# A change to a kernel

A Trainium2 kernel in raw Bass. Each change is traced through the code before it is run; then its result is given, and at the end why.

## The inputs

From the reference program:

~~~python
kernel_name = 'mk_seq_preln_d2_jaxref_r4_95ff60'
~~~

The reference program's inputs, by name, type and shape:

~~~text
L0_attn_x: float32 [4, 1024, 256]
L0_attn_Wq: float32 [512, 256]
L0_attn_Wkv_down: float32 [64, 256]
L0_attn_Wk_up: float32 [512, 64]
L0_attn_Wv_up: float32 [512, 64]
L0_attn_Wo: float32 [256, 512]
L0_ffn_w1_w: float32 [1024, 256]
L0_ffn_w1_s: float32 [1024]
L0_ffn_w2_w: float32 [1024, 256]
L0_ffn_w2_s: float32 [1024]
L0_ffn_h1_w: float32 [1024, 1024]
L0_ffn_h1_s: float32 [1024]
L0_ffn_h2_w: float32 [1024, 1024]
L0_ffn_h2_s: float32 [1024]
L0_ffn_w3_w: float32 [256, 1024]
L0_ffn_w3_s: float32 [256]
L1_attn_wq: float32 [256, 256]
L1_attn_wk: float32 [256, 256]
L1_attn_wv: float32 [256, 256]
L1_attn_wo: float32 [256, 256]
L1_ffn_w_gate: int32 [768, 256]
L1_ffn_w_up: int32 [768, 256]
L1_ffn_w_down: int32 [256, 768]
~~~

## The kernel

This version passes the check below. Parts that the changes do not touch are left out, as marked.

~~~python
from contextlib import ExitStack
import numpy as np
import concourse.bass as bass
from concourse import mybir
F32 = mybir.dt.float32
F32R = mybir.dt.float32r
I32 = mybir.dt.int32
ALU = mybir.AluOpType
ACT = mybir.ActivationFunctionType
AX = mybir.AxisListType
B, T, D = 4, 1024, 256
NT = T // 128
# ... lines 13 to 17 left out
    def sb(self, name, shape, dt=F32):
        return self.ctx.enter_context(self.nc.sbuf_tensor(f"{self.tag}_{name}", shape, dt))
    def ps(self, name, shape):
        return self.ctx.enter_context(self.nc.psum_tensor(f"{self.tag}_{name}", shape, F32))
    def sem(self, name):
        self.sems.append(self.nc.alloc_semaphore(f"s_{self.tag}_{name}"))
        return self.sems[-1]
# ... lines 25 to 30 left out
        self.eng, self.passed = eng, {}
    def wait_ge(self, sem, value):
        if self.passed.get(sem, 0) < value:
            self.passed[sem] = value
            self.eng.wait_ge(sem, value)
    def wait_free(self, ring, key):
        for sem, value in ring.freed(key):
            self.wait_ge(sem, value)
class Ring:
    def __init__(self, place, name, n, order, double=()):
        self.n, self.at, self.full_at, self.freed_by = n, {}, {}, {}
# ... lines 42 to 44 left out
        for key in order:
            first, width = place_at % n, 2 if key[0] in double else 1
# ... lines 47 to 55 left out
    def slot(self, key):
        return self.at[key]
    def full(self, key):
        return self.full_sems[self.at[key]]
    def free(self, key):
        return self.free_sems[self.at[key]]
    def filled(self, key):
        return self.full(key), self.full_at[key]
    def emptied(self, key):
        return self.free(key), self.full_at[key]
    def freed(self, key):
        return [self.emptied(k) for k in self.freed_by[key]]
def f32(ap):
    return ap.bitcast(F32)
def mm(pe, out, lhsT, rhs, start=True, stop=True):
    return pe.eng.matmul(out, lhsT, rhs, start=start, stop=stop, skip_group_check=True)
def products(pe, out, terms):
    for i, (w, x) in enumerate(terms):
        ins = mm(pe, out, w, x, i == 0, i == len(terms) - 1)
# ... lines 75 to 77 left out
class Norm:
    def __init__(self, p, n, banks, ring):
        self.n, self.banks, self.ring = n, banks, ring
        self.halves = n // 4
        self.x = p.sb("ln_x", [128, n, D])
        self.stat = p.sb("ln_stat", [128, n, 6])
# ... lines 84 to 102 stand in the diff
        dve.wait_ge(self.s_stat, self.n * i + hi)
        for t in range(lo, hi):
            dve.eng.bn_aggr(self.mv[:, t, :], self.stat[:, t, :]).then_inc(self.s_aggr)
    def eps(self, dve, i):
        dve.wait_ge(self.s_aggr, self.n * (i + 1))
        dve.wait_ge(self.s_pow, i)
# ... lines 109 to 111 left out
    def power(self, pool, i):
        pool.wait_ge(self.s_half, 1)
        pool.wait_ge(self.s_ve, i + 1)
        pool.wait_ge(self.s_scaled, self.n * i)
        pool.eng.tensor_tensor(self.rstd[:, :], self.ve[:, :], self.minus_half[:, :], ALU.pow).then_inc(self.s_pow)
    def scale(self, dve, i, lo, hi):
        dve.wait_ge(self.s_pow, i + 1)
# ... lines 119 to 124 stand in the diff
        pe.wait_free(self.ring, key)
        pe.wait_ge(self.s_scaled, self.n * i + 4 * half + 4)
        for k in range(4):
            ins = pe.eng.transpose(bank[:, 128 * k:128 * k + 128], self.x[:, 4 * half + k, 128 * f:128 * f + 128], ident)
        ins.then_inc(self.ring.full(key))
# ... lines 130 to 133 left out
        key = ("turn", i, f, half)
# ... lines 135 to 138 left out
    def turn_dve(self, dve, i, f, half):
        key = ("turn", i, f, half)
        cols = slice(512 * half, 512 * half + 512)
        dve.wait_ge(self.s_hi, self.turns(i, f, half))
        dve.eng.tensor_tensor(self.lo[:, f, cols], self.banks[self.ring.slot(key)][:, :], f32(self.hi[:, f, cols]),
                              ALU.subtract).then_inc(self.ring.free(key))
def attention_a(nc, x_in, x_out, weights, c_ident, scratch):
    NH, NG, NP, AHEAD = 2, 4, 6, 6
    SCALE = 64 ** -0.5
    UB = 2 * NG
    NU = B * UB
# ... lines 150 to 161 stand in the diff
    def latent_at(u, j):
        return u // UB + 1 if u // UB + 1 < B and (u % UB, j) == (6, 0) else None
# ... lines 164 to 183 stand in the diff
            n = 2 * (m + AHEAD)
            out += [("max", n), ("max", n + 1)] if n < STEPS else []
            out += [("out", *pending)] if pending else []
            pending = out_at(u, j)
            out += [("q", query_at(u, j))] if query_at(u, j) else []
            out += [("latent", latent_at(u, j), half) for half in range(2)] if latent_at(u, j) else []
# ... lines 190 to 197 stand in the diff
        psS = [p.ps(f"S{i}", [128, 2, 512]) for i in range(2)]
        psO = p.ps("O", [128, 512])
        psX = p.ps("X", [128, 3, 512])
        X = Ring(p, "x", 3, x_order(), double=("max",))
        norm = Norm(p, NT, [psX[:, i, :] for i in range(3)], X)
        Kh, Kl = [[p.sb(f"K{j}{i}", [128, T], F32R) for i in range(2)] for j in "hl"]
        Qh, Ql = [[p.sb(f"Q{j}{i}", [128, 512], F32R) for i in range(3)] for j in "hl"]
        M = [p.sb(f"M{i}", [128, 512], F32R) for i in range(3)]
        spread = p.sb("spread", [128, 128], F32R)
        ones = p.sb("ones", [128, 64])
        V = [p.sb(f"V{i}", [128, NT, 64]) for i in range(2)]
        P = [p.sb(f"P{i}", [128, NH, 512]) for i in range(NP)]
        wkd = [p.sb(f"wkd{i}", [128, 2, 128], F32R) for i in range(2)]
        wq = [p.sb(f"wq{i}", [128, 2, 512], F32R) for i in range(2)]
# ... lines 212 to 220 stand in the diff
        xres = [p.sb(f"xres{i}", [128, 256]) for i in range(4)]
        s_ident, s_identr, s_fill = p.sem("ident"), p.sem("identr"), p.sem("fill")
        s_raw = [p.sem(f"raw{i}") for i in range(4)]
        s_prod, s_whi, s_wlo = p.sem("prod"), p.sem("whi"), p.sem("wlo")
        s_lathi, s_qhi, s_max = p.sem("lathi"), p.sem("qhi"), p.sem("max")
# ... lines 226 to 240 stand in the diff
            b, r = divmod(u, UB)
            return b, r // 2, r % 2
# ... lines 243 to 275 stand in the diff
                sp.wait_ge(*X.emptied(("sums", u)))
                sp.wait_ge(s_rout, 16 * u)
                for h in range(NH):
                    sp.eng.dma_start(rcol[64 * h:64 * h + 64, :], total[64 * h:64 * h + 1, :]).then_inc(s_total, 16)
            def move_inverse(u):
                sp.wait_ge(s_rcol, u + 1)
                if u >= 2:
                    sp.wait_ge(s_rinv[u % 2], 32 * (u // 2))
                    sp.wait_ge(s_on, u - 1)
                sp.eng.dma_start(scratch[u % 2].rearrange("h (p c) -> (h p) c", c=8), rcol[:, :]).then_inc(s_rout, 16)
                sp.wait_ge(s_rout, 16 * (u + 1))
                for h in range(NH):
                    sp.eng.dma_start(rinv[u % 2][64 * h:64 * h + 64, :], scratch[u % 2][h].partition_broadcast(64)).then_inc(s_rinv[u % 2], 16)
# ... lines 289 to 293 left out
            def store(b, t):
                i = out_index(b, t)
                sp.wait_ge(*X.emptied(("out", b, t)))
# ... lines 297 to 304 stand in the diff
                    load_residual(*out_at(u, j))
                if rows_at(u, j):
# ... lines 307 to 319 stand in the diff
                    load_residual(b, t + 4)
            for i in range(4):
                sp.wait_ge(s_store[i], 16 * B * NT // 4)
        def scalar(eng):
            act = Engine(eng)
            def latent_high(b, half):
                key, cols = ("latent", b, half), slice(512 * half, 512 * half + 512)
# ... lines 327 to 333 stand in the diff
                key = ("q", u)
# ... lines 335 to 341 stand in the diff
                act.wait_ge(*X.filled(key))
                if b >= 2:
                    act.wait_ge(s_pv, NT * UB * (b - 1))
                act.eng.activation(V[b % 2][:, :, :], bank(key).rearrange("p (t n) -> p t n", t=NT), ACT.Copy).then_inc(X.free(key))
            def keep_rows(u):
# ... lines 347 to 350 left out
                act.eng.activation(mrow[u % 2][:, :], bank(key)[0:NH * 4, 0:128], ACT.Copy).then_inc(X.free(key))
            def exponent(n):
                act.wait_ge(s_scores, n + 1)
                if n >= NP:
# ... lines 355 to 361 stand in the diff
                b, g, half = unit(u)
                act.wait_ge(s_pv, NT * (u + 1))
                if b >= 2:
                    act.wait_ge(s_oh, out_index(b - 2, 4 * half + 3) + 1)
                    act.wait_ge(s_ol, out_index(b - 2, 4 * half + 3) + 1)
                act.eng.activation(ON[b % 2][:, g, 512 * half:512 * half + 512], psO[:, :], ACT.Copy).then_inc(s_os)
            def keep_sums(u):
                key = ("sums", u)
                act.wait_ge(*X.filled(key))
                act.wait_ge(s_total, 32 * u)
                act.eng.activation(total[:, :], bank(key), ACT.Copy).then_inc(X.free(key))
            def out_high(b, t):
                i = out_index(b, t)
                act.wait_ge(*scaled(b, t))
                if i >= 2:
                    act.wait_ge(*X.filled(("out", *divmod(i - 2, NT))))
# ... lines 378 to 390 stand in the diff
                latent_high(0, half)
# ... lines 392 to 404 stand in the diff
                    keep_out(u - 1)
# ... lines 406 to 413 left out
                    keep_rows(rows_at(u, j))
# ... lines 415 to 429 stand in the diff
            dve.eng.memset(ones[:, :], 1.0).then_inc(s_fill)
            dve.eng.memset(f32(spread[:, :]), 0.0).then_inc(s_fill)
            for i in range(3):
                dve.eng.memset(f32(M[i][:, :]), 0.0).then_inc(s_fill)
            dve.wait_ge(s_fill, 2)
# ... lines 435 to 446 stand in the diff
                dve.eng.tensor_tensor(Kl[b % 2][:, cols], bank(key), f32(Kh[b % 2][:, cols]), ALU.subtract).then_inc(X.free(key))
            def query_low(u):
                key = ("q", u)
                dve.wait_ge(s_qhi, u + 1)
                dve.eng.tensor_tensor(Ql[u % 3][:, :], bank(key), f32(Qh[u % 3][:, :]), ALU.subtract).then_inc(X.free(key))
# ... lines 452 to 484 stand in the diff
            def invert(u):
                dve.wait_ge(s_total, 32 * (u + 1))
                dve.eng.reciprocal(rcol[:, :], rcol[:, :]).then_inc(s_rcol)
            def out_low(b, t):
                cols = slice(128 * t, 128 * t + 128)
                dve.wait_ge(s_oh, out_index(b, t) + 1)
                dve.eng.tensor_tensor(osp[t % 2][1][:, :, :], ON[b % 2][:, :, cols], f32(osp[t % 2][0][:, :, :]), ALU.subtract).then_inc(s_old)
            def residual(b, t):
                key, i = ("out", b, t), out_index(b, t)
# ... lines 494 to 500 stand in the diff
            for i in range(2):
                for k in range(2):
                    dve.wait_ge(s_whi, 2 + 2 * i + k)
                    to, hi = [w[:, k, :].rearrange("p (g i n) -> p g i n", g=NG, i=2)[:, :, i, :] for w in (wq[1], f32(wq[0]))]
                    dve.eng.tensor_tensor(to, psS[i][:, k, 0:256].rearrange("p (g n) -> p g n", g=NG), hi, ALU.subtract).then_inc(s_wlo)
            for i in range(4):
                norm.turn_dve(dve, 0, i % 2, i // 2)
            for half in range(2):
# ... lines 509 to 519 stand in the diff
            for m, (u, j) in enumerate(turns()):
                for n in (2 * (m + AHEAD), 2 * (m + AHEAD) + 1):
                    if n < STEPS:
# ... lines 523 to 530 left out
                        latent_low(latent_at(u, j), half)
# ... lines 532 to 551 stand in the diff
            norm.fill(pool)
            norm.power(pool, 0)
            def scale_out(u):
                b, g, half = unit(u)
                to = ON[b % 2][:, g, 512 * half:512 * half + 512]
                pool.wait_ge(s_os, u + 1)
                pool.wait_ge(s_rinv[u % 2], 32 * (u // 2 + 1))
# ... lines 559 to 574 stand in the diff
            def out_low(b, t):
                cols = slice(128 * t, 128 * t + 128)
# ... lines 577 to 595 stand in the diff
                key, cols = ("latent", b, half), slice(512 * half, 512 * half + 512)
                pe.wait_free(X, key)
                norm.parts_ready(pe, b, half)
                terms = [x for f in range(2) for x in hilo((wkd[0][:, f, :], wkd[1][:, f, :]), (norm.hi[:, f, cols], norm.lo[:, f, cols]))]
                products(pe, bank(key), terms).then_inc(X.full(key))
            def query(u):
                b, g, half = unit(u)
                key, cols, m = ("q", u), slice(512 * half, 512 * half + 512), slice(128 * g, 128 * g + 128)
                pe.wait_free(X, key)
                norm.parts_ready(pe, b, half)
                terms = [x for f in range(2) for x in hilo((wq[0][:, f, m], wq[1][:, f, m]), (norm.hi[:, f, cols], norm.lo[:, f, cols]))]
                products(pe, bank(key), terms).then_inc(X.full(key))
            def values(b):
# ... lines 609 to 612 left out
                for t in range(NT):
                    terms = [(k[b % 2][0:64, 128 * t:128 * t + 128], identr[0:64, 0:64]) for k in (Kh, Kl)]
                    ins = products(pe, bank(key)[:, 64 * t:64 * t + 64], terms)
                ins.then_inc(X.full(key))
            def maxima(n):
                u, key = n // NT, ("max", n)
                q, kh = divmod(n % NT, 2)
                kt = Kh[u // UB % 2]
# ... lines 621 to 635 stand in the diff
                b, cols = u // UB, slice(128 * t, 128 * t + 128)
                pe.wait_ge(*X.emptied(("q", u)))
                for half in range(2):
                    pe.wait_ge(*X.emptied(("latent", b, half)))
                pe.wait_ge(s_rows[u % 3], 32 * (u // 3 + 1))
                pe.wait_ge(s_exp, n - 1)
                terms = ((Kh[b % 2], cols, Qh[u % 3]), (Kh[b % 2], cols, Ql[u % 3]), (Kl[b % 2], cols, Qh[u % 3]), (spread, slice(0, 128), M[u % 3]))
                for i, (w, c, x) in enumerate(terms):
                    for h in range(NH):
                        rows = slice(64 * h, 64 * h + 64)
                        ins = mm(pe, psS[n % 2][:, h, :], w[rows, c], x[rows, :], i == 0, i == 3)
                ins.then_inc(s_scores)
            def weigh(n):
# ... lines 649 to 652 left out
                if t == 0:
                    pe.wait_ge(s_os, u)
                for h in range(NH):
                    ins = mm(pe, psO[64 * h:64 * h + 64, :], V[b % 2][:, t, :], P[n % NP][:, h, :], t == 0, t == NT - 1)
                ins.then_inc(s_pv)
# ... lines 658 to 666 stand in the diff
                pe.wait_free(X, key)
                pe.wait_ge(s_oh, out_index(b, t) + 1)
                pe.wait_ge(*low_done(b, t))
# ... lines 670 to 681 stand in the diff
                norm.turn_pe(pe, 0, i % 2, i // 2, ident[:, :])
            pe.wait_ge(s_wlo, 1)
            for half in range(2):
                latent(0, half)
            pe.wait_ge(s_wlo, 5)
            for u in range(2):
# ... lines 688 to 705 stand in the diff
                if ahead < STEPS:
# ... lines 707 to 709 left out
                if ahead < STEPS:
# ... lines 711 to 725 left out
                        norm.turn_pe(pe, turn_at(u, j)[0], f, turn_at(u, j)[1], ident[:, :])
# ... lines 727 to 740 stand in the diff
            block.scalar(scalar)
# ... lines 742 to 754 left out
        ins = mm(pe, out, w[0][i], xs[1][i], False, i == n - 1)
    return ins
def ffn_b(nc, x_in, x_out, weights, c_ident):
# ... lines 758 to 774 left out
    with ExitStack() as ctx:
# ... lines 776 to 779 left out
        norm = Norm(p, 4, banks, R)
# ... lines 781 to 789 left out
        s_const, s_raw, s_raw3 = p.sem("const"), p.sem("raw"), p.sem("raw3")
        s_raw_h = {n: [p.sem(f"{n}{c}") for c in range(8)] for n in ("h1_w", "h2_w")}
        s_whi, s_wlo = p.sem("whi"), p.sem("wlo")
        s_hi, s_lo = p.sem("hi"), p.sem("lo")
# ... lines 794 to 834 left out
            def store(block):
                sp.wait_ge(*R.emptied(("back", block, 3)))
                sp.eng.dma_start(tokens(x_out, block), xres[:, :, :]).then_inc(s_store, 16)
# ... lines 838 to 1105 left out
        norm = Norm(p, 4, banks, R)
# ... lines 1107 to 1114 left out
        s_ident, s_raw, s_cast = p.sem("ident"), [p.sem(f"raw{i}") for i in range(3)], p.sem("cast")
        s_whi, s_wlo, s_low = p.sem("whi"), p.sem("wlo"), p.sem("low")
        s_hi, s_lo = p.sem("hi"), p.sem("lo")
# ... lines 1118 to 1124 left out
            def store(block):
                sp.wait_ge(*R.emptied(("down", block, 3)))
                sp.eng.dma_start(tokens(x_out, block), xres[block % 2][:, :, :]).then_inc(s_store[block % 2], 16)
# ... lines 1128 to 1301 left out
def attention_c(nc, x_in, x_out, weights, c_ident, c_rope, scratch):
    NH, NG, NP, LEAD = 4, 4, 2, 10
    SCALE = 16 ** -0.5
    UB = 2 * NG
    NU = B * UB
    STEPS = NU * NT
    OUT_AT = (0, 3, 5, 8, 11, 13, 16, 18)
    TAIL = [(B - 1, t) for t in range(2, NT)]
# ... lines 1310 to 1313 left out
    def norm_at(u, t):
        b, r = divmod(u, UB)
        return (b + 1, t) if b + 1 < B and r == 1 and t < 5 else None
# ... lines 1317 to 1332 left out
    def out_at(u, t):
        b, n = u // UB - 1, 8 * (u % UB) + t
        if b >= 0 and n in OUT_AT:
            return b, OUT_AT.index(n)
        return (B - 1, (t - 5) // 2) if u == NU - 1 and t in (5, 7) else None
# ... lines 1338 to 1341 left out
    EARLY = [(0, 0, what, half) for what in "kq" for half in range(2)]
# ... lines 1343 to 1373 left out
        psS = [p.ps(f"S{i}", [128, 2, 512]) for i in range(2)]
        psO = p.ps("O", [128, 512])
        psX = [p.ps(f"X{i}", [128, 512]) for i in range(3)]
        X = Ring(p, "x", 3, x_order())
        norm = Norm(p, NT, psX, X)
        KT = [p.sb(f"K{i}", [128, NH, T], F32R) for i in range(2)]
        QT = [p.sb(f"Q{i}", [128, NH, 512], F32R) for i in range(3)]
        P = [p.sb(f"P{i}", [128, NH, 512]) for i in range(NP)]
# ... lines 1382 to 1387 left out
        mraw = [p.sb(f"mraw{i}", [128, NH * 8]) for i in range(2)]
        m1 = p.sb("m1", [128, NH, 4])
# ... lines 1390 to 1392 left out
        rinv = p.sb("rinv", [128, 4, NH])
# ... lines 1394 to 1396 left out
        s_ident, s_identr, s_fill, s_ones = p.sem("ident"), p.sem("identr"), p.sem("fill"), p.sem("ones")
        s_raw, s_rope = [p.sem(f"raw{i}") for i in range(4)], p.sem("rope")
        s_whi, s_wlo = p.sem("whi"), p.sem("wlo")
# ... lines 1400 to 1402 left out
        s_max = p.sem("max")
        s_rows = [p.sem(f"rows{i}") for i in range(3)]
        s_scores, s_exp, s_pv, s_os = p.sem("scores"), p.sem("exp"), p.sem("pv"), p.sem("os")
        s_rinv, s_oh = p.sem("rinv"), p.sem("oh")
        s_xres, s_store = [p.sem(f"xres{i}") for i in range(4)], [p.sem(f"store{i}") for i in range(4)]
        names = ("q", "k", "v", "wo")
        flat = P[0][:, :, :].rearrange("p a n -> p (a n)")
# ... lines 1410 to 1423 left out
        def out_index(b, t):
            return NT * b + t
# ... lines 1426 to 1472 left out
            def store(b, t):
                i = out_index(b, t)
                sp.wait_ge(*X.emptied(("out", b, t)))
                sp.eng.dma_start(x_tiles(x_out, b)[:, t, :], xres[i % 4][:, :]).then_inc(s_store[i % 4], 16)
# ... lines 1477 to 1553 left out
            def out_high(b, t):
                key, i = ("back", b, t), out_index(b, t)
                act.wait_ge(*X.filled(key))
                if i >= 2:
                    act.wait_ge(*X.filled(("out", *divmod(i - 2, NT))))
                src = psX[X.slot(key)][:, 0:256].rearrange("p (f n) -> p f n", f=2)
                act.eng.activation(osp[t % 2][0][:, :, :], src, ACT.Copy).then_inc(s_oh)
# ... lines 1561 to 1643 left out
            def out_low(b, t):
                key = ("back", b, t)
                src = psX[X.slot(key)][:, 0:256].rearrange("p (f n) -> p f n", f=2)
                dve.wait_ge(s_oh, out_index(b, t) + 1)
                dve.eng.tensor_tensor(osp[t % 2][1][:, :, :], src, f32(osp[t % 2][0][:, :, :]), ALU.subtract).then_inc(X.free(key))
            def residual(b, t):
                key, i = ("out", b, t), out_index(b, t)
                dve.wait_ge(*X.filled(key))
                dve.wait_ge(s_xres[i % 4], 16 * (i // 4 + 1))
                dve.eng.tensor_tensor(xres[i % 4][:, :], psX[X.slot(key)][:, 0:256], xres[i % 4][:, :], ALU.add).then_inc(X.free(key))
# ... lines 1654 to 1781 left out
            def project_out(b, t):
                key, (oh, ol), wo = ("out", b, t), osp[t % 2], wr["wo"]
                pe.wait_free(X, key)
                pe.wait_ge(*X.emptied(("back", b, t)))
                terms = [x for f in range(2) for x in ((oh[:, f, :], wo[0][:, f, :]), (ol[:, f, :], wo[0][:, f, :]), (oh[:, f, :], wo[1][:, f, :]))]
                products(pe, psX[X.slot(key)][:, 0:256], terms).then_inc(X.full(key))
# ... lines 1788 to 1849 left out
    sums = [nc.dram_tensor(f"sums{i}", [2, 512], F32, kind="Internal").ap() for i in range(2)]
# ... lines 1851 to 1885 left out
    ins = {n: nc.dram_tensor(f"in_{n}", a.shape, mybir.dt.from_np(a.dtype), kind="ExternalInput").ap() for n, a in arrays.items()}
# ... lines 1887 to 1890 left out
~~~

## The check

Each version is built for the chip and then run in the instruction-level simulator with its race detector on. The run must end, and the outputs must be finite and agree with the reference within bounds. A version can fail by a data race, a semaphore race, a deadlock, NaN or inf, wrong values, a read of memory that it has not written, or a refusal by the build. The simulator fills memory that was never written with NaN and refuses most reads of bytes that still belong to an earlier tile.

## Change 1, to the kernel above

~~~diff
--- before.py
+++ after.py
@@ -84,19 +84,23 @@
         self.mv = p.sb("ln_mv", [128, n, 2])
         self.ve = p.sb("ln_ve", [128, n])
         self.rstd = p.sb("ln_rstd", [128, n])
+        self.shift = p.sb("ln_shift", [128, n])
         self.minus_half = p.sb("ln_minus_half", [128, n])
         self.hi = p.sb("ln_hi", [128, 2, n * 128], F32R)
         self.lo = p.sb("ln_lo", [128, 2, n * 128], F32R)
-        self.s_x, self.s_stat, self.s_aggr = p.sem("ln_x"), p.sem("ln_stat"), p.sem("ln_aggr")
+        self.s_x, self.s_stat, self.s_aggr = [p.sem(f"ln_x{j}") for j in range(self.halves)], p.sem("ln_stat"), p.sem("ln_aggr")
         self.s_ve, self.s_half, self.s_pow = p.sem("ln_ve"), p.sem("ln_half"), p.sem("ln_pow")
+        self.s_shift = p.sem("ln_shift")
         self.s_scaled, self.s_hi = p.sem("ln_scaled"), p.sem("ln_hi")
     def load(self, sp, i, src):
         for half in range(self.halves if i else 0):
             for f in range(2):
                 sp.wait_ge(*self.ring.filled(("turn", i - 1, f, half)))
-        sp.eng.dma_start(self.x[:, :, :], src).then_inc(self.s_x, 16)
+        for j in range(self.halves):
+            sp.eng.dma_start(self.x[:, 4 * j:4 * j + 4, :], src[:, 4 * j:4 * j + 4, :]).then_inc(self.s_x[j], 16)
     def stats(self, dve, i, lo, hi):
-        dve.wait_ge(self.s_x, 16 * (i + 1))
+        for j in range(lo // 4, (hi - 1) // 4 + 1):
+            dve.wait_ge(self.s_x[j], 16 * (i + 1))
         dve.wait_ge(self.s_scaled, self.n * i)
         for t in range(lo, hi):
             dve.eng.bn_stats(self.stat[:, t, :], self.x[:, t, :]).then_inc(self.s_stat)
@@ -119,6 +123,15 @@
         for t in range(lo, hi):
             dve.eng.tensor_scalar(self.x[:, t, :], self.x[:, t, :], self.mv[:, t, 0:1], self.rstd[:, t:t + 1],
                                   ALU.subtract, ALU.mult).then_inc(self.s_scaled)
+    def offset(self, dve, i):
+        dve.wait_ge(self.s_pow, i + 1)
+        dve.wait_ge(self.s_scaled, self.n * i)
+        dve.eng.scalar_tensor_tensor(self.shift[:, :], self.mv[:, :, 0], -1.0, self.rstd[:, :], ALU.mult, ALU.mult).then_inc(self.s_shift)
+    def scale_act(self, act, i, lo, hi):
+        act.wait_ge(self.s_shift, i + 1)
+        for t in range(lo, hi):
+            act.eng.activation(self.x[:, t, :], self.x[:, t, :], ACT.Identity, bias=self.shift[:, t:t + 1],
+                               scale=self.rstd[:, t:t + 1]).then_inc(self.s_scaled)
     def turn_pe(self, pe, i, f, half, ident):
         key = ("turn", i, f, half)
         bank = self.banks[self.ring.slot(key)]
@@ -150,12 +163,14 @@
     STEPS = NU * NT
     PAIRS = STEPS // 2
     TAIL = [(B - 1, t) for t in range(NT)]
+    EARLY = 8
     def load_at(u, j):
         b, r = divmod(u, UB)
         return b + 1 if b + 1 < B and (r, j) == (1, 0) else None
     def norm_at(u, j):
-        b, n = u // UB, 4 * (u % UB) + j - 16
-        return (b + 1, n) if b + 1 < B and 0 <= n < 5 else None
+        b, n = u // UB, 4 * (u % UB) + j
+        at = (13, 14, 17, 18, 19, 20, 21)
+        return (b + 1, at.index(n)) if b + 1 < B and n in at else None
     def turn_at(u, j):
         b, n = u // UB, 4 * (u % UB) + j - 22
         return (b + 1, n) if b + 1 < B and 0 <= n < 2 else None
@@ -164,20 +179,22 @@
     def values_at(u, j):
         return u // UB + 1 if u // UB + 1 < B and (u % UB, j) == (6, 2) else None
     def query_at(u, j):
-        return u + 2 if j == 1 and u + 2 < NU else None
+        return u + 2 if j == 0 and u + 2 < NU else None
     def rows_at(u, j):
         return u + 1 if j == 2 and u + 1 < NU else None
     def sums_at(u, j):
-        return u - 1 if j == 2 and u else None
+        return u - 1 if j == 1 and u else None
+    def way_at(u, j):
+        return u - 1 if j == 3 and 1 <= u < 5 else None
     def out_at(u, j):
-        return divmod(u - UB, NT) if j == 2 and u >= UB else None
+        return divmod(u - UB, NT) if j == 1 and u >= UB else None
     def turns():
         return [divmod(m, 4) for m in range(PAIRS)]
     def x_order():
         out = [("turn", 0, i % 2, i // 2) for i in range(4)] + [("latent", 0, half) for half in range(2)]
         out += [("q", u) for u in range(2)] + [("values", 0)]
         for n in range(2 * AHEAD):
-            out += [("max", n)]
+            out += [("max", n)] if early_banks(n) is None else []
             out += [("rows", 0)] if n == NT - 1 else []
         pending = None
         for m, (u, j) in enumerate(turns()):
@@ -190,8 +207,11 @@
             out += [("values", values_at(u, j))] if values_at(u, j) else []
             out += [("rows", rows_at(u, j))] if rows_at(u, j) else []
             out += [("turn", turn_at(u, j)[0], f, turn_at(u, j)[1]) for f in range(2)] if turn_at(u, j) else []
+            out += [("way", way_at(u, j))] if way_at(u, j) is not None else []
             out += [("sums", sums_at(u, j))] if sums_at(u, j) is not None else []
-        return out + [("out", b, t) for b, t in TAIL[:2]] + [("sums", NU - 1)] + [("out", b, t) for b, t in TAIL[2:]]
+        return out + [("sums", NU - 1)] + [("out", b, t) for b, t in TAIL]
+    def early_banks(n):
+        return n % 3 - 1 if n < 2 * AHEAD and n % 3 else None
     with ExitStack() as ctx:
         p = Place(nc, ctx, "a")
         ident, identr = p.sb("ident", [128, 128]), p.sb("identr", [128, 128], F32R)
@@ -212,9 +232,10 @@
         wo = [p.sb(f"wo{i}", [128, NG, 256], F32R) for i in range(2)]
         accd, accp = [p.sb(f"accd{i}", [128, NH, 512]) for i in range(2)], p.sb("accp", [128, NH, 512])
         mraw = [p.sb(f"mraw{i}", [128, NT, NH]) for i in range(2)]
-        m1, mneg = p.sb("m1", [128, NH, 4]), p.sb("mneg", [128, NH, 4], F32R)
+        mneg = p.sb("mneg", [128, NH, 4], F32R)
         mrow = [p.sb(f"mrow{i}", [NH * 4, 128], F32R) for i in range(2)]
         total, rcol = p.sb("total", [128, 512]), p.sb("rcol", [128, 8])
+        wraw = p.sb("wraw", [128, NG, 320])
         rinv = [p.sb(f"rinv{i}", [128, 512]) for i in range(2)]
         ON = [p.sb(f"ON{i}", [128, NG, T]) for i in range(2)]
         osp = [[p.sb(f"osp{i}{j}", [128, NG, 128], F32R) for j in "hl"] for i in range(2)]
@@ -226,15 +247,16 @@
         s_rows = [p.sem(f"rows{i}") for i in range(3)]
         s_scores, s_exp, s_pv, s_os = p.sem("scores"), p.sem("exp"), p.sem("pv"), p.sem("os")
         s_addd, s_addp = p.sem("addd"), p.sem("addp")
-        s_total, s_rcol, s_rout = p.sem("total"), p.sem("rcol"), p.sem("rout")
+        s_total, s_rcol, s_rout, s_last = p.sem("total"), p.sem("rcol"), p.sem("rout"), p.sem("last")
+        s_early, s_taken, s_way = p.sem("early"), p.sem("taken"), p.sem("way")
         s_rinv = [p.sem(f"rinv{i}") for i in range(2)]
         s_on, s_oh, s_ol, s_old = p.sem("on"), p.sem("oh"), p.sem("ol"), p.sem("old")
         s_xres, s_store = [p.sem(f"xres{i}") for i in range(4)], [p.sem(f"store{i}") for i in range(4)]
-        flat = [P[i][:, :, :].rearrange("p a n -> p (a n)") for i in range(4)]
+        flat = [P[i][:, :, :].rearrange("p a n -> p (a n)") for i in range(3)]
         raw_q = flat[0].rearrange("p (g n) -> p g n", g=NG)
-        raw_o = flat[1].rearrange("p (g n) -> p g n", g=NG)
-        raw_kv = flat[2][:, 0:512].rearrange("p (w g n) -> p w g n", w=2, g=NG)
-        raw_d = flat[3][:, 0:256].rearrange("p (k n) -> p k n", k=2)
+        raw_k = flat[1][:, 0:256].rearrange("p (g n) -> p g n", g=NG)
+        raw_d = flat[2][:, 0:256].rearrange("p (k n) -> p k n", k=2)
+        raw_v, raw_o = wraw[:, :, 0:64], wraw[:, :, 64:320]
         def x_tiles(ap, b):
             return ap[b].rearrange("(t p) d -> p t d", p=128)
         def unit(u):
@@ -243,33 +265,35 @@
         def bank(key):
             return psX[:, X.slot(key), :]
         def max_bank(n, h):
+            if early_banks(n) is not None:
+                return psS[early_banks(n)][:, h, :]
             return psX[:, (X.slot(("max", n)) + h) % 3, :]
         def p_freed_by_adds(n):
             u, t = divmod(n, NT)
-            if t in (0, 1, 4):
-                return s_addd, 2 * u + (2 if t == 4 else 1)
-            return s_addp, 5 * u + {2: 1, 3: 1, 5: 2, 6: 3, 7: 4}[t]
+            if t in (4, 5, 7):
+                return s_addd, 2 * u + (2 if t == 7 else 1)
+            return s_addp, 5 * u + {0: 1, 1: 1, 2: 2, 3: 3, 6: 4}[t]
         def out_index(b, t):
             return NT * b + t
         def scaled(b, t):
-            return s_on, UB * b + 7 + t // 4
+            return s_on, UB * b + 7 + (t - 3 if b == B - 1 and t >= 4 else t // 4)
         def low_done(b, t):
-            return (s_old, t + 1) if b == B - 1 else (s_ol, out_index(b, t) + 1)
+            return (s_old, t - 3) if b == B - 1 and t >= 4 else (s_ol, out_index(b, t) + 1)
         def sync(eng):
             sp = Engine(eng)
             norm.load(sp, 0, x_tiles(x_in, 0))
             sp.eng.dma_start(ident[:, :], c_ident).then_inc(s_ident, 16)
             sp.eng.dma_start(raw_q, weights["Wq"].rearrange("(g p) n -> p g n", p=128)).then_inc(s_raw[0], 16)
-            for i, n in enumerate(("Wk_up", "Wv_up")):
-                sp.eng.dma_start(raw_kv[:, i, :, :], weights[n].rearrange("(g p) n -> p g n", p=128)).then_inc(s_raw[2], 16)
+            sp.eng.dma_start(raw_k, weights["Wk_up"].rearrange("(g p) n -> p g n", p=128)).then_inc(s_raw[1], 16)
             for i in range(2):
-                sp.eng.dma_start(raw_d[:, :, 64 * i:64 * i + 64], weights["Wkv_down"].rearrange("(k p) n -> p k n", p=128)).then_inc(s_raw[3], 16)
-            sp.eng.dma_start(raw_o, weights["Wo"].rearrange("(g p) n -> p g n", p=128)).then_inc(s_raw[1], 16)
+                sp.eng.dma_start(raw_d[:, :, 64 * i:64 * i + 64], weights["Wkv_down"].rearrange("(k p) n -> p k n", p=128)).then_inc(s_raw[2], 16)
+            sp.eng.dma_start(raw_v, weights["Wv_up"].rearrange("(g p) n -> p g n", p=128)).then_inc(s_raw[3], 16)
+            sp.eng.dma_start(raw_o, weights["Wo"].rearrange("(g p) n -> p g n", p=128)).then_inc(s_raw[3], 16)
             def move_rows(u):
                 sp.wait_ge(*X.emptied(("rows", u)))
                 sp.wait_ge(s_scores, NT * (u - 2))
                 if u < 3:
-                    sp.wait_ge(s_fill, 5)
+                    sp.wait_ge(s_fill, 7)
                 for h in range(NH):
                     sp.eng.dma_start(f32(M[u % 3][64 * h:64 * h + 1, :]), f32(mrow[u % 2][4 * h:4 * h + 4, :])).then_inc(s_rows[u % 3], 16)
             def move_sums(u):
@@ -297,8 +321,8 @@
                 sp.eng.dma_start(x_tiles(x_out, b)[:, t, :], xres[i % 4][:, :]).then_inc(s_store[i % 4], 16)
             move_rows(0)
             for m, (u, j) in enumerate(turns()):
-                if j == 0 and u > UB:
-                    store(*divmod(u - 1 - UB, NT))
+                if j == 3 and u >= UB:
+                    store(*divmod(u - UB, NT))
                 if load_at(u, j):
                     norm.load(sp, load_at(u, j), x_tiles(x_in, load_at(u, j)))
                 if out_at(u, j):
@@ -307,13 +331,10 @@
                     move_rows(rows_at(u, j))
                 if sums_at(u, j) is not None:
                     move_sums(sums_at(u, j))
-                if j == 3 and u:
+                if j == 2 and u:
                     move_inverse(u - 1)
-            store(B - 2, NT - 1)
             for b, t in TAIL[:4]:
                 load_residual(b, t)
-            move_sums(NU - 1)
-            move_inverse(NU - 1)
             for i, (b, t) in enumerate(TAIL):
                 store(b, t)
                 if i < 4:
@@ -327,7 +348,6 @@
                 act.wait_ge(*X.filled(key))
                 if b >= 2:
                     act.wait_ge(s_scores, NT * UB * (b - 1))
-                    act.wait_ge(*X.filled(("max", NT * UB * (b - 1) - 1)))
                     act.wait_ge(*X.filled(("values", b - 2)))
                 act.eng.activation(Kh[b % 2][:, cols], bank(key), ACT.Copy).then_inc(s_lathi)
             def query_high(u):
@@ -335,7 +355,6 @@
                 act.wait_ge(*X.filled(key))
                 if u >= 3:
                     act.wait_ge(s_scores, NT * (u - 2))
-                    act.wait_ge(*X.filled(("max", NT * (u - 2) - 1)))
                 act.eng.activation(Qh[u % 3][:, :], bank(key), ACT.Copy).then_inc(s_qhi)
             def keep_values(b):
                 key = ("values", b)
@@ -355,7 +374,7 @@
                     act.wait_ge(s_pv, n - NP + 1)
                     act.wait_ge(*p_freed_by_adds(n - NP))
                 elif n == 0:
-                    act.wait_ge(s_prod, 2)
+                    act.wait_ge(s_prod, 1)
                     act.wait_ge(s_wlo, 5)
                 act.eng.activation(P[n % NP][:, :, :], psS[n % 2][:, :, :], ACT.Exp, scale=SCALE).then_inc(s_exp)
             def keep_out(u):
@@ -378,13 +397,14 @@
                 act.eng.activation(osp[t % 2][0][:, :, :], ON[b % 2][:, :, 128 * t:128 * t + 128], ACT.Copy).then_inc(s_oh)
             act.wait_ge(s_ident, 16)
             act.eng.activation(identr[:, :], ident[:, :], ACT.Copy).then_inc(s_identr)
-            act.wait_ge(s_raw[3], 32)
+            act.wait_ge(s_raw[2], 32)
             act.eng.activation(wkd[0][:, :, :], raw_d, ACT.Copy).then_inc(s_whi)
             act.wait_ge(s_prod, 1)
             for i in range(2):
                 for k in range(2):
                     to = wq[0][:, k, :].rearrange("p (g i n) -> p g i n", g=NG, i=2)[:, :, i, :]
                     act.eng.activation(to, psS[i][:, k, 0:256].rearrange("p (g n) -> p g n", g=NG), ACT.Copy).then_inc(s_whi)
+            norm.scale_act(act, 0, 0, NT)
             for i in range(4):
                 norm.turn_act(act, 0, i % 2, i // 2)
             for half in range(2):
@@ -392,13 +412,14 @@
             for u in range(2):
                 query_high(u)
             keep_values(0)
-            act.wait_ge(s_prod, 2)
-            for i in range(2):
-                rows = slice(64 * i, 64 * i + 64)
-                to = wo[0][rows, :, :].rearrange("p (k g) n -> p k (g n)", k=2)
-                act.eng.activation(to, psS[i][rows, :, :], ACT.Copy).then_inc(s_whi)
+            def way_high(i):
+                rows, g = slice(64 * (i % 2), 64 * (i % 2) + 64), slice(2 * (i // 2), 2 * (i // 2) + 2)
+                act.wait_ge(*X.filled(("way", i)))
+                act.eng.activation(wo[0][rows, g, :], bank(("way", i))[rows, :].rearrange("p (g n) -> p g n", g=2), ACT.Copy).then_inc(s_way)
             keep_rows(0)
             for m, (u, j) in enumerate(turns()):
+                if out_at(u, j):
+                    out_high(*out_at(u, j))
                 for n in (2 * m, 2 * m + 1):
                     exponent(n)
                 if j == 0 and u:
@@ -415,15 +436,15 @@
                 if turn_at(u, j):
                     for f in range(2):
                         norm.turn_act(act, turn_at(u, j)[0], f, turn_at(u, j)[1])
+                if way_at(u, j) is not None:
+                    way_high(way_at(u, j))
                 if sums_at(u, j) is not None:
                     keep_sums(sums_at(u, j))
-                if out_at(u, j):
-                    out_high(*out_at(u, j))
+                if norm_at(u, j) and norm_at(u, j)[1] >= 5:
+                    half = norm_at(u, j)[1] - 5
+                    norm.scale_act(act, norm_at(u, j)[0], 4 * half, 4 * half + 4)
             keep_out(NU - 1)
-            for b, t in TAIL[:2]:
-                out_high(b, t)
-            keep_sums(NU - 1)
-            for b, t in TAIL[2:]:
+            for b, t in TAIL:
                 out_high(b, t)
         def vector(eng):
             dve = Engine(eng)
@@ -435,12 +456,12 @@
             for h in range(NH):
                 dve.eng.memset(f32(spread[64 * h:64 * h + 1, :]), 1.0).then_inc(s_fill)
             def norm_step(b, i):
-                if i < 2:
-                    norm.stats(dve, b, 4 * i, 4 * i + 4)
-                elif i == 2:
+                if i < 4:
+                    norm.stats(dve, b, 2 * i, 2 * i + 2)
+                elif i == 4:
                     norm.eps(dve, b)
-                else:
-                    norm.scale(dve, b, 4 * (i - 3), 4 * (i - 3) + 4)
+                elif i == 5:
+                    norm.offset(dve, b)
             def latent_low(b, half):
                 key, cols = ("latent", b, half), slice(512 * half, 512 * half + 512)
                 dve.wait_ge(s_lathi, 2 * b + half + 1)
@@ -452,33 +473,37 @@
             def reduce(n):
                 u, t, key = n // NT, n % NT, ("max", n)
                 if t == 0 and u >= 2:
-                    dve.wait_ge(s_max, 2 * (u - 2) + 1)
-                dve.wait_ge(*X.filled(key))
-                first = X.slot(key)
-                if first < 2:
-                    dve.eng.tensor_reduce(mraw[u % 2][:, t, :], psX[:, first:first + 2, :], AX.X, ALU.max).then_inc(X.free(key))
+                    dve.wait_ge(s_max, u - 1)
+                if early_banks(n) is not None:
+                    dve.wait_ge(s_early, 2 * (n // 3) + n % 3)
+                    dve.eng.tensor_reduce(mraw[u % 2][:, t, :], psS[early_banks(n)][:, :, :], AX.X, ALU.max).then_inc(s_taken)
                 else:
-                    dve.eng.tensor_reduce(mraw[u % 2][:, t, 0:1], max_bank(n, 0), AX.X, ALU.max)
-                    dve.eng.tensor_reduce(mraw[u % 2][:, t, 1:2], max_bank(n, 1), AX.X, ALU.max).then_inc(X.free(key))
+                    dve.wait_ge(*X.filled(key))
+                    first = X.slot(key)
+                    if first < 2:
+                        dve.eng.tensor_reduce(mraw[u % 2][:, t, :], psX[:, first:first + 2, :], AX.X, ALU.max).then_inc(X.free(key))
+                    else:
+                        dve.eng.tensor_reduce(mraw[u % 2][:, t, 0:1], max_bank(n, 0), AX.X, ALU.max)
+                        dve.eng.tensor_reduce(mraw[u % 2][:, t, 1:2], max_bank(n, 1), AX.X, ALU.max).then_inc(X.free(key))
                 if t == NT - 1:
                     halves = mraw[u % 2][:, :, :].rearrange("p (q k) h -> p h q k", k=2)
-                    for k in range(3):
-                        dve.wait_ge(*X.emptied(("max", n - 2 + k)))
-                    dve.wait_ge(s_max, 2 * u)
-                    dve.eng.tensor_tensor(m1[:, :, :], halves[:, :, :, 0], halves[:, :, :, 1], ALU.max).then_inc(s_max)
-                    dve.wait_ge(s_max, 2 * u + 1)
+                    for k in range(n - 2, n + 1):
+                        if early_banks(k) is None:
+                            dve.wait_ge(*X.emptied(("max", k)))
+                        else:
+                            dve.wait_ge(s_taken, 2 * (k // 3) + k % 3)
                     if u:
                         dve.wait_ge(*X.filled(("rows", u - 1)))
-                    dve.eng.tensor_scalar(mneg[:, :, :], m1[:, :, :], -1.0, None, ALU.mult).then_inc(s_max)
+                    dve.eng.tensor_reduce(mneg[:, :, :], halves, AX.X, ALU.max, negate=True).then_inc(s_max)
             def add(n):
                 u, t = divmod(n, NT)
                 acc = accd[u % 2]
-                if t == 1:
+                if t == 5:
                     dve.wait_ge(s_exp, n + 1)
                     if u >= 2:
                         dve.wait_ge(*X.filled(("sums", u - 2)))
                     dve.eng.tensor_tensor(acc[:, :, :], P[(n - 1) % NP][:, :, :], P[n % NP][:, :, :], ALU.add).then_inc(s_addd)
-                elif t == 4:
+                elif t == 7:
                     dve.wait_ge(s_exp, n + 1)
                     dve.wait_ge(s_addd, 2 * u + 1)
                     dve.eng.tensor_tensor(acc[:, :, :], acc[:, :, :], P[n % NP][:, :, :], ALU.add).then_inc(s_addd)
@@ -494,7 +519,7 @@
                 dve.wait_ge(*X.filled(key))
                 dve.wait_ge(s_xres[i % 4], 16 * (i // 4 + 1))
                 dve.eng.tensor_tensor(xres[i % 4][:, :], bank(key)[:, 0:256], xres[i % 4][:, :], ALU.add).then_inc(X.free(key))
-            for i in range(5):
+            for i in range(6):
                 norm_step(0, i)
             dve.wait_ge(s_whi, 1)
             dve.eng.tensor_tensor(wkd[1][:, :, :], raw_d, f32(wkd[0][:, :, :]), ALU.subtract).then_inc(s_wlo)
@@ -509,11 +534,11 @@
                 latent_low(0, half)
             for u in range(2):
                 query_low(u)
-            for i in range(2):
-                rows = slice(64 * i, 64 * i + 64)
-                to, hi = [w.rearrange("p (k g) n -> p k (g n)", k=2) for w in (wo[1][rows, :, :], f32(wo[0][rows, :, :]))]
-                dve.wait_ge(s_whi, 6 + i)
-                dve.eng.tensor_tensor(to, psS[i][rows, :, :], hi, ALU.subtract).then_inc(s_wlo)
+            def way_low(i):
+                rows, g = slice(64 * (i % 2), 64 * (i % 2) + 64), slice(2 * (i // 2), 2 * (i // 2) + 2)
+                dve.wait_ge(s_way, i + 1)
+                dve.eng.tensor_tensor(wo[1][rows, g, :], bank(("way", i))[rows, :].rearrange("p (g n) -> p g n", g=2),
+                                      f32(wo[0][rows, g, :]), ALU.subtract).then_inc(X.free(("way", i)))
             for n in range(2 * AHEAD):
                 reduce(n)
             pending = None
@@ -532,20 +557,27 @@
                 if turn_at(u, j):
                     for f in range(2):
                         norm.turn_dve(dve, turn_at(u, j)[0], f, turn_at(u, j)[1])
+                if way_at(u, j) is not None:
+                    way_low(way_at(u, j))
                 if m:
                     for n in (2 * m - 2, 2 * m - 1):
                         add(n)
-                if j == 3 and u:
+                if j == 2 and u:
                     invert(u - 1)
                 if norm_at(u, j):
                     norm_step(*norm_at(u, j))
-            for b, t in TAIL:
+            add(STEPS - 1)
+            key = ("sums", NU - 1)
+            dve.wait_ge(*X.filled(key))
+            for t in range(4):
+                cols = slice(128 * t, 128 * t + 128)
+                ins = dve.eng.reciprocal(rinv[1][:, cols], bank(key)[:, cols])
+                ins.then_inc(X.free(key) if t == 3 else s_last)
+                residual(B - 1, t)
+            for b, t in TAIL[4:]:
                 out_low(b, t)
-                if t not in (0, 4):
+                if t > 4:
                     residual(b, t - 1)
-                if t == 3:
-                    residual(b, t)
-                    invert(NU - 1)
             residual(*TAIL[-1])
         def gpsimd(eng):
             pool = Engine(eng)
@@ -559,16 +591,16 @@
                 pool.eng.tensor_tensor(to, to, rinv[u % 2][:, :], ALU.mult).then_inc(s_on)
             def add(n):
                 u, t = divmod(n, NT)
-                if t in (0, 1, 2, 4):
+                if t not in (1, 2, 3, 6):
                     return
                 pool.wait_ge(s_exp, n + 1)
-                if t == 3:
+                if t == 1:
                     pool.wait_ge(s_addp, 5 * u)
                     pool.eng.tensor_tensor(accp[:, :, :], P[(n - 1) % NP][:, :, :], P[n % NP][:, :, :], ALU.add).then_inc(s_addp)
                 else:
-                    pool.wait_ge(s_addp, 5 * u + t - 4)
+                    pool.wait_ge(s_addp, 5 * u + min(t, 4) - 1)
                     pool.eng.tensor_tensor(accp[:, :, :], accp[:, :, :], P[n % NP][:, :, :], ALU.add).then_inc(s_addp)
-                if t == NT - 1:
+                if t == 6 and u < NU - 1:
                     pool.wait_ge(s_addp, 5 * u + 4)
                     pool.wait_ge(s_addd, 2 * u + 2)
                     pool.eng.tensor_tensor(accd[u % 2][:, :, :], accd[u % 2][:, :, :], accp[:, :, :], ALU.add).then_inc(s_addp)
@@ -577,19 +609,24 @@
                 pool.wait_ge(s_oh, out_index(b, t) + 1)
                 pool.eng.tensor_tensor(osp[t % 2][1][:, :, :], ON[b % 2][:, :, cols], f32(osp[t % 2][0][:, :, :]), ALU.subtract).then_inc(s_ol)
             for m, (u, j) in enumerate(turns()):
+                if out_at(u, j):
+                    out_low(*out_at(u, j))
                 if m:
                     for n in (2 * m - 2, 2 * m - 1):
                         add(n)
-                if j == 1 and u >= 2:
+                if j == 0 and u >= 2:
                     scale_out(u - 2)
-                if norm_at(u, j) and norm_at(u, j)[1] == 2:
+                if norm_at(u, j) and norm_at(u, j)[1] == 4:
                     norm.power(pool, norm_at(u, j)[0])
-                if out_at(u, j):
-                    out_low(*out_at(u, j))
-            for n in (STEPS - 2, STEPS - 1):
-                add(n)
-            for u in (NU - 2, NU - 1):
-                scale_out(u)
+            scale_out(NU - 2)
+            add(STEPS - 2)
+            for b, t in TAIL[:4]:
+                out_low(b, t)
+            pool.wait_ge(s_os, NU)
+            for t in range(4):
+                to, cols = ON[1][:, NG - 1, 512 + 128 * t:640 + 128 * t], slice(128 * t, 128 * t + 128)
+                pool.wait_ge(*((s_last, t + 1) if t < 3 else X.emptied(("sums", NU - 1))))
+                pool.eng.tensor_tensor(to, to, rinv[1][:, cols], ALU.mult).then_inc(s_on)
         def tensor(eng):
             pe = Engine(eng)
             def latent(b, half):
@@ -621,15 +658,20 @@
                 pe.wait_ge(s_qhi, u + 1)
                 for half in range(2):
                     pe.wait_ge(s_lathi, 2 * (u // UB) + half + 1)
-                pe.wait_free(X, key)
+                if early_banks(n) is None:
+                    pe.wait_free(X, key)
+                elif n >= 3:
+                    pe.wait_ge(s_taken, 2 * (n // 3 - 1) + n % 3)
+                else:
+                    pe.wait_ge(s_wlo, 5)
                 for h in range(NH):
                     rows = slice(64 * h, 64 * h + 64)
                     ins = mm(pe, max_bank(n, h), Qh[u % 3][rows, 128 * q:128 * q + 128], kt[rows, 512 * kh:512 * kh + 512])
-                ins.then_inc(X.full(key))
+                ins.then_inc(X.full(key) if early_banks(n) is None else s_early)
             def max_rows(u):
                 key = ("rows", u)
                 pe.wait_free(X, key)
-                pe.wait_ge(s_max, 2 * u + 2)
+                pe.wait_ge(s_max, u + 1)
                 mm(pe, bank(key)[0:NH * 4, 0:128], mneg[:, :, :].rearrange("p h q -> p (h q)"), identr[:, :]).then_inc(X.full(key))
             def scores(n):
                 u, t = divmod(n, NT)
@@ -658,9 +700,20 @@
             def sums(u):
                 key = ("sums", u)
                 pe.wait_free(X, key)
-                pe.wait_ge(s_addp, 5 * u + 5)
-                for h in range(NH):
-                    ins = mm(pe, bank(key)[64 * h:64 * h + 64, :], ones[:, :], accd[u % 2][:, h, :])
+                pe.wait_ge(s_addp, 5 * u + (5 if u < NU - 1 else 4))
+                pe.wait_ge(s_addd, 2 * u + 2)
+                terms = (accd[u % 2],) if u < NU - 1 else (accd[u % 2], accp)
+                for i, acc in enumerate(terms):
+                    for h in range(NH):
+                        ins = mm(pe, bank(key)[64 * h:64 * h + 64, :], ones[:, :], acc[:, h, :], i == 0, i == len(terms) - 1)
+                ins.then_inc(X.full(key))
+            def way(i):
+                key, rows = ("way", i), slice(64 * (i % 2), 64 * (i % 2) + 64)
+                pe.wait_free(X, key)
+                pe.wait_ge(s_raw[3], 32)
+                for k in range(2):
+                    g = 2 * (i // 2) + k
+                    ins = mm(pe, bank(key)[rows, 256 * k:256 * k + 256], raw_v[rows, g, :], raw_o[rows, g, :])
                 ins.then_inc(X.full(key))
             def project_out(b, t):
                 key, (oh, ol) = ("out", b, t), osp[t % 2]
@@ -670,12 +723,12 @@
                 terms = [x for g in range(NG) for x in ((oh[:, g, :], wo[0][:, g, :]), (ol[:, g, :], wo[0][:, g, :]), (oh[:, g, :], wo[1][:, g, :]))]
                 products(pe, bank(key)[:, 0:256], terms).then_inc(X.full(key))
             pe.wait_ge(s_raw[0], 16)
-            pe.wait_ge(s_raw[2], 32)
+            pe.wait_ge(s_raw[1], 16)
             for k in range(2):
                 for g in range(NG):
                     for i in range(2):
                         rows = slice(64 * i, 64 * i + 64)
-                        ins = mm(pe, psS[i][:, k, 64 * g:64 * g + 64], raw_q[rows, g, 128 * k:128 * k + 128], raw_kv[rows, 0, g, :])
+                        ins = mm(pe, psS[i][:, k, 64 * g:64 * g + 64], raw_q[rows, g, 128 * k:128 * k + 128], raw_k[rows, g, :])
             ins.then_inc(s_prod)
             pe.wait_ge(s_ident, 16)
             for i in range(4):
@@ -688,18 +741,12 @@
                 query(u)
             pe.wait_ge(s_identr, 1)
             values(0)
-            pe.wait_ge(s_raw[1], 16)
-            for g in range(NG):
-                for i in range(2):
-                    rows, cols = slice(64 * i, 64 * i + 64), slice(256 * (g % 2), 256 * (g % 2) + 256)
-                    ins = mm(pe, psS[i][rows, g // 2, cols], raw_kv[rows, 1, g, :], raw_o[rows, g, :])
-            ins.then_inc(s_prod)
             for n in range(2 * AHEAD):
                 maxima(n)
                 if n == NT - 1:
                     max_rows(0)
             pe.wait_ge(s_fill, 7)
-            pe.wait_ge(s_wlo, 7)
+            pe.wait_ge(s_taken, EARLY)
             pending = None
             for m, (u, j) in enumerate(turns()):
                 ahead = 2 * (m + AHEAD)
@@ -727,14 +774,14 @@
                 if m:
                     for n in (2 * m - 2, 2 * m - 1):
                         weigh(n)
+                if way_at(u, j) is not None:
+                    way(way_at(u, j))
                 if sums_at(u, j) is not None:
                     sums(sums_at(u, j))
             for n in (STEPS - 2, STEPS - 1):
                 weigh(n)
-            for b, t in TAIL[:2]:
-                project_out(b, t)
             sums(NU - 1)
-            for b, t in TAIL[2:]:
+            for b, t in TAIL:
                 project_out(b, t)
         with nc.Block() as block:
             block.sync(sync)
~~~

### Trace

1. Hunks in order.
- Norm: `shift`, `s_shift`, and `s_x` split per half; new `offset` (DVE) and `scale_act` (ACT).
- Schedule: `norm_at` has 7 entries; query j=0, sums j=1, out j=1; new `way_at`. The tail order of `x_order` is now `sums(NU-1)`, then all TAIL outs.
- `early_banks` puts 8 early maxima in psS.
- Buffers: `m1` dropped, `wraw` added, raw views moved, `s_last/s_early/s_taken/s_way` added.
- Adds are redistributed over DVE and Pool; `scaled` and `low_done` have new counts.
- SP: raw loads, store at j=3, inverse at j=2, last sums/inverse moves removed.
- ACT: max waits dropped, `s_prod` 2 to 1, `way_high`, out_high first in the turn.
- DVE: norm steps, `reduce`, `add`, `way_low`, new tail. Pool: new tail. PE: early maxima, two-term last sums, `way`, new tail.

2. Norm. Do the split loads cover the reads? `stats(0,2)` waits `s_x[0]` and `stats(4,6)` waits `s_x[1]`, each at 16*(i+1), one DMA per load. `offset` reads `mv` after the `s_aggr` wait in `eps`, and `rstd` after `s_pow`. Its operands are [128,8] SBUF with an immediate -1.0, all starting at partition 0. `scale_act` computes x*rstd + (-mean*rstd); scale and bias are [128,1] pointers, which the Trainium skill's ScalarE page allows. For i=1, `stats` and `power` wait `s_scaled` 8, so `mv`, `rstd` and `shift` are not overwritten early. `turn_pe` waits 8i+4*half+4, met by the ACT increments.

3. Does the norm order block? At n=19 DVE does `eps` and Pool does `power`; at n=20 DVE does `offset`, then ACT scales half 0 after its exponents; at n=21 half 1; the turns come at 22 and 23. Index 6 makes `norm_step` do nothing. On DVE the norm step is last in its turn, and ACT's earlier work in that turn does not need it. No cycle shows.

4. Early maxima. n = 1,2,4,5,7,8,10,11 use psS[0],[1],[0],[1] and so on. The count 2*(n//3)+n%3 gives 1..8, equal to EARLY. n=4 waits `s_taken` 1 (n=1 read), and n=11 waits 2*2+2=6 (n=8 read). n=1 and 2 wait `s_wlo` 5, after the last weight reads of psS. Scores come after `s_taken` 8. For n=7 the merge waits `s_taken` 4, `emptied(max 6)` and `s_taken` 5. Earlier reduces are older on DVE, which the skill's ScalarE/VectorE queue note calls strict FIFO.

5. `mneg` by `tensor_reduce(..., negate=True)`: input view [128,2,4,2], reducing the last dim to [128,2,4]. Max carries no low-precision sum. The Trainium skill does not say what `negate` does. If it negated the inputs instead, the shift would be -min of a pair of half maxima, still a common shift cancelled by the softmax, so only overflow could matter. Counts: `s_max` is u+1 per unit for `max_rows`, and u-1 before `mraw` reuse frees unit u-2. These agree.

6. Raw views. P[0], P[1] hold raw_q and raw_k, read by the product before `s_prod` 1. P[2] holds raw_d, read by ACT and by the DVE op that makes `s_wlo` 1. exponent(0) waits `s_prod` 1 and `s_wlo` 5. raw_v and raw_o live in `wraw`, which nothing overwrites; `way` waits `s_raw[3]` 32, the total of both DMAs.

7. Adds. Pool per unit: t=1, 2, 3, 6 and the final merge, 5 increments; DVE: t=5 and 7, two increments. `p_freed_by_adds` maps 0,1 to 1; 2 to 2; 3 to 3; 6 to 4; and 4,5 / 7 to DVE 1 / 2. Pool waits 5u+min(t,4)-1: 1, 2, 3 for t=2, 3, 6. For u=31 the merge is skipped, so `s_addp` ends at 159 = 5*31+4, which is the value `sums(31)` waits for. These close.

8. `way`: i=0..3 at (1..4, j=3), after turn and before sums both in `x_order` and on PE. Output rows 64*(i%2) match wo rows, with columns 256 per g. ACT writes wo[0], then `s_way`, then DVE writes wo[1] and frees the slot. Later ring reuse makes PE wait for that free well before the first out at u=8.

9. Dropped max waits in `latent_high` and `query_high`: `s_scores` 8*(u-2) remains, and the maxima of that unit precede its scores on PE, whose matmuls complete in program order. This closes.

10. The last unit's inverse. `s_on` is 31 after `scale_out(30)`, then four increments give 32..35; `scaled(3,4)` asks 24+7+1=32 and `scaled(3,7)` asks 35. rinv[1] was last read by `scale_out(29)`, older on Pool than the adds that `sums(31)` waits for, so the DVE overwrite is ordered.

11. The DVE tail against the ring. Can `residual(3,2)` be reached and passed? The ring X has 3 slots, `first = place_at % n`, and only `max` is double. The last keys are sums(31), out(3,0), out(3,1), out(3,2), .... With sums(31) in slot s, out(3,0) takes s+1, out(3,1) takes s+2, and out(3,2) returns to s (mod 3). The bookkeeping lines of Ring are left out, but four single keys in three round-robin slots leave no other place for out(3,2).

So `project_out(3,2)` on PE does `pe.wait_free(X, key)`, meaning `emptied(sums 31)`. Who makes that? DVE does: `ins.then_inc(X.free(key) if t == 3 else s_last)`, only at t=3. The DVE loop by hand:
- t=0: reciprocal to `s_last` 1; residual(3,0) waits out(3,0) filled, slot s+1. PE can fill it: ACT `out_high(3,0)` needs `s_on` 31, present from `scale_out(30)`, and Pool's `out_low` for t=0 precedes its `s_last` waits. It passes.
- t=1: reciprocal to `s_last` 2; residual(3,1), slot s+2. It passes likewise.
- t=2: reciprocal to `s_last` 3; residual(3,2) does `dve.wait_ge(*X.filled(key))` on slot s at a count one above that of sums(31).
- t=3: the reciprocal that frees slot s is never issued.

PE waits for DVE's fourth reciprocal, and DVE waits for PE's third output product.

12. Could anything else release it? In the old code ACT freed the sums in `keep_sums(NU-1)`, but that call is removed from ACT's tail. No other printed line increments the free semaphore for sums(31). The `passed` cache cannot skip either wait, since both values are new highs for their semaphores. The cycle does not depend on timing.

13. Forecast: the cycle of step 11 is met on every schedule at the end of the first attention kernel, with out(3,2) on PE and residual(3,2) on DVE stuck for ever. The other changes closed with agreeing counts; the meaning of `negate` is open but mild. No race or refusal was found to come first, so a deadlock is expected.

Verdict before the run: it deadlocks (chance of passing: 4 in 100).

### Result

The version deadlocked.

~~~text
DeadlockException: Deadlock detected!
simulate(): machine quiescent with 7 timeline(s) still parked — deadlock:
  Core 0: DVE waits for PE, PE waits for DVE.
  The program has branches, so an instruction said to be still to come may never run.
  Core 0: DVE is stuck at I-3255 (EventSemaphore, just before kernel.py:521): s_a_xfull2 (Sem102) is 132 and must be >= 133. PE I-8749 (Matmult, kernel.py:71) would add 1, but comes 12 instructions after I-8737, where PE is stuck; 1 more instruction would add to it.
  Core 0: PE is stuck at I-8737 (EventSemaphore, just before kernel.py:71): s_a_xfree2 (Sem105) is 131 and must be >= 132. DVE I-3256 (TensorTensor, kernel.py:521) would add 1, but comes 1 instruction after I-3255, where DVE is stuck; 2 more instructions would add to it.
  Core 0: SP is stuck at I-620 (DMACopy, kernel.py:321): s_a_xfree2 (Sem105) is 131 and must be >= 133. DVE I-3256 (TensorTensor, kernel.py:521) would add 1, but comes 1 instruction after I-3255, where DVE is stuck; 2 more instructions would add to it.
  Core 0: ACT is stuck at I-1942 (Activation, kernel.py:397): s_a_xfull2 (Sem102) is 132 and must be >= 133. PE I-8749 (Matmult, kernel.py:71) would add 1, but comes 12 instructions after I-8737, where PE is stuck; 1 more instruction would add to it.
  Core 0: PL is stuck at I-3929 (TensorTensor, kernel.py:629): s_a_xfree2 (Sem105) is 131 and must be >= 132. DVE I-3256 (TensorTensor, kernel.py:521) would add 1, but comes 1 instruction after I-3255, where DVE is stuck; 2 more instructions would add to it.
~~~

## Trying a fix

Step 11 found it. DVE's I-3255 is the wait of residual(3,2) for s_a_xfull2 133. PE's I-8737 waits in project_out(3,2) for s_a_xfree2 132, which only DVE's unissued fourth reciprocal supplies. SP, ACT and PL wait behind them. All four reciprocals must precede residual(3,2).

~~~diff
--- before.py
+++ after.py
@@ -574,4 +574,5 @@
                 ins = dve.eng.reciprocal(rinv[1][:, cols], bank(key)[:, cols])
                 ins.then_inc(X.free(key) if t == 3 else s_last)
+            for t in range(4):
                 residual(B - 1, t)
             for b, t in TAIL[4:]:
~~~

The four reciprocals need only the filled sums bank, so s_a_xfree2 reaches 132 before any residual waits. PE then fills out(3,2), and residuals 0 to 3 free the slots for outs 3 to 6. Every count stays the same, and out_low(3,4) still comes after residual(3,3). The risk is a fault the deadlock hid: the sliced scaling on Pool, the values from negate, or the split loads in the later kernels. The first two agree on paper. Chance of passing: 87 in 100.

The patched version passed the check.

The pass confirms that the cycle is gone and that no second fault was hidden behind it in the simulator; the patched version was not run on a chip. The fourth reciprocal was not the only increment of `s_a_xfree2` still to come, as the text before the patch says: the message names I-3256, the add of residual(3,2), but that one stands behind the stuck wait I-3255. The patch cures the fault, and every reciprocal and residual stays. It gives up the interleaving of residuals 0 and 1 with the reciprocals, which the cycle did not require: those two could stay in the first loop, with only residuals 2 and 3 after it.

## Why change 1 failed

The rule comes from the code, with the Trainium skill's statement that VectorE queues are strict FIFO: on an in-order engine, the instruction that frees a slot must not stand behind a wait for the slot's next key, nor for a key that the filling engine fills after that one. Before the change, ACT freed the last sums with one copy in `keep_sums(NU - 1)`, which waited for no residual of a key later in the ring than the sums. A chip would hang too (not run).

The trace in hindsight. Step 11 decided it. Its slot placement rested on left-out Ring lines; the message confirms it, since both stuck semaphores belong to one slot of the ring.

Two steps are false in part. Step 12 says that no other printed line increments the free semaphore for sums(31). That semaphore belongs to the slot, so the add in `residual` for out(3,2) increments it too, as the message shows. That add comes after DVE's stuck wait, so it cannot release PE and the conclusion stands. Step 9 says of both functions "`s_scores` 8*(u-2) remains"; in `latent_high` the remaining wait is `s_scores` at `NT * UB * (b - 1)`, that is 64*(b-1). The conclusion of step 9 is unaffected.

The pass of the patched version, which keeps `negate=True`, shows that `negate` does no harm to the checked result in the simulator. Since step 5 holds either meaning harmless short of overflow, the pass does not tell which one applies.

To carry over. When the work that frees a shared ring slot is split into several instructions interleaved with consumers of later keys, check that no consumer placed before the freeing piece waits for a key that reuses that same slot, or for a key that the filling engine fills after it.
